# A change to a kernel

A Trainium2 kernel in raw Bass. Each change is traced through the code before it is run; then its result is given, and at the end why.

## The inputs

From the reference program:

~~~python
kernel_name = 'mk_perceiver_d1_seqx_r8_f3d151'
~~~

The reference program's inputs, by name, type and shape:

~~~text
x: float32 [32, 32, 256]
ctx_512: float32 [32, 257, 64]
L0_xattn_Wq: float32 [2048, 256]
L0_xattn_w_kc_q: float32 [16, 128, 192]
L0_xattn_w_kc_kv: float32 [16, 128, 64]
L0_xattn_W_qr: float32 [16, 192, 64]
L0_xattn_W_kr: float32 [16, 64, 64]
L0_xattn_Wo: float32 [256, 2048]
L0_attn_wq_codes: float32 [256, 2048]
L0_attn_wq_scales: float32 [8, 2048]
L0_attn_bq: float32 [2048]
L0_attn_wk_codes: float32 [256, 2048]
L0_attn_wk_scales: float32 [8, 2048]
L0_attn_bk: float32 [2048]
L0_attn_wv_codes: float32 [256, 2048]
L0_attn_wv_scales: float32 [8, 2048]
L0_attn_bv: float32 [2048]
L0_attn_wo_codes: float32 [2048, 256]
L0_attn_wo_scales: float32 [64, 256]
L0_attn_bo: float32 [256]
L0_ffn_router_weight: float32 [64, 256]
L0_ffn_gate_up_proj: float32 [64, 256, 192]
L0_ffn_down_proj: float32 [64, 96, 256]
~~~

## The kernel

This version passes the check below. Parts that the changes do not touch are left out, as marked.

~~~python
import concourse.bass as bass
from concourse import mybir
from contextlib import ExitStack
B, S, D = 32, 32, 256
NL, DC, DQ, R = 257, 64, 192, 64
H, HD = 16, 128
F = H * HD
E, I, TOPK, CAP = 64, 96, 8, 128
P = 128
T = B * S // P
BT = P // S
DCH = D // P
HP = H // 2
ROWS = BT * H * S // P
RB = ROWS // BT
QC = DQ // 2
GH = 4
GROUPS = H // GH
# ... lines 19 to 39 left out
FILL_AT = {3: 28, 8: 16, 12: 110}
SPREAD_AT = {13: 0, 14: 1, 15: 2, 16: 3}
WS = 16.0
STEPS = ROWS + 5
# ... lines 44 to 53 stand in the diff
SLINKS = NLINKS + 5
RLINKS = NLINKS + 11
NB = 8
FREE = 1
def build(nc, x, ctx_in, Wq, kcq, kckv, Wqr, Wkr, Wo_x, codes, scales, bq, bk, bv, bo, rw, gup, dnp,
# ... lines 59 to 62 left out
    with ctx:
        def sb(name, shape, dt=f32):
            return ctx.enter_context(nc.sbuf_tensor(name, shape, dt))
        def sem(name):
            return ctx.enter_context(nc.semaphore(name))
        bank = [ctx.enter_context(nc.psum_tensor(f"bank{n}", [P, 512], f32)) for n in range(8)]
        XE = nc.dram_tensor("expert_rows", [E * CAP, ROW], f32, kind="Internal").ap()
        Y = nc.dram_tensor("pair_rows", [PAIRS, D], f32, kind="Internal").ap()
        ident = sb("ident", [P, P])
        before = sb("before", [P, P], bf16)
# ... lines 73 to 82 left out
        Wh = sb("Wh", [P, 8, 2048], f16)
        Wl = sb("Wl", [P, 8, 2048], f16)
# ... lines 85 to 102 left out
        pr = sb("pr", [P, 2 * RB, NL])
# ... lines 104 to 116 left out
        SPACE = 4 * 2048 + 2 * 256 + 2 * 512 + 2 * 512
        space = sb("space", [P, SPACE])
        at = [0]
        def cut(n, parts=P):
# ... lines 121 to 137 left out
        at[0] = 0
# ... lines 139 to 148 left out
        diag = sb("diag", [P, H, P])
# ... lines 150 to 173 left out
        ring = sb("ring", [P, NB * (DCH * 2 * I + D)])
        gu0 = ring[:, 0:NB * DCH * 2 * I].rearrange("p (n c f) -> p n c f", n=NB, c=DCH)
        dn0 = ring[0:I, NB * DCH * 2 * I:].rearrange("p (n d) -> p n d", n=NB)
        NW1 = NW - NB
        Wlf = Wl[:, :, :].rearrange("p u f -> p (u f)").bitcast(f32)
        gu1 = Wlf[:, 0:NW1 * DCH * 2 * I].rearrange("p (n c f) -> p n c f", n=NW1, c=DCH)
# ... lines 180 to 188 stand in the diff
        hh = Wf[0:I, 1152:1536].rearrange("p (n t) -> p n t", n=NT)
        ye = Wf[:, 1536:1536 + NYE * D].rearrange("p (n d) -> p n d", n=NYE)
        xe = Wf[:, 3584:3584 + NB * ROW].rearrange("p (n d) -> p n d", n=NB)
        picked = Wf[:, 6144:6144 + NT * 2 * TOPK].rearrange("p (n a k) -> p n a k", n=NT, a=2)
        pick = Wf[:, 6200:6200 + NT * 2].rearrange("p (n a) -> p n a", n=NT)
        TBANK = (bank[0], bank[1], bank[6])
        GBANK = (bank[2], bank[3], bank[7])
        etok = sb("etok", [P, NYE], u32)
        ysum = [space[:, n * TOPK * D:(n + 1) * TOPK * D] for n in range(5)]
        ysum += [M[:, :, :].rearrange("p a b -> p (a b)"), N[:, :, :].rearrange("p a b -> p (a b)"),
                 pr[:, :, :].rearrange("p a b -> p (a b)")[:, 0:TOPK * D]]
        x_in, tab_in, rw_in, bias_in, obias_in, ctx_ld, zero_out = (sem(n) for n in (
            "x_in", "tables_in", "router_in", "biases_in", "obias_in", "context_in", "zero_out"))
        pairs_zero = sem("pairs_zero")
        rope_in = [sem("fold_rope_in0"), sem("fold_rope_in1")]
# ... lines 204 to 209 stand in the diff
        pairs_in = [sem(f"pair_rows_in{t}") for t in range(T)]
        scat, h3_free, stored = sem("scattered"), sem("h3_free"), sem("stored")
        consts, iotas, zeroed, pool_link, rw_t, rwT_ready, w_done = (sem(n) for n in (
            "consts", "iotas", "zeroed", "pool_link", "router_transposed", "rwT_ready", "w_done"))
        w_mul, w_high, bv_split = sem("w_dequantised"), sem("w_high"), sem("bv_split")
        f_a, f_b, f_ta, f_td, f_g, f_gd, f_n, f_na, f_q, f_qd, f_m, f_md = (sem(n) for n in (
            "f_rope_transposed", "f_transposed", "f_act_copied", "f_dve_copied", "f_G", "f_G_copied", "f_N", "f_N_copied",
            "f_Q", "f_Q_copied", "f_M", "f_M_copied"))
        xf = [sem("x_filled0"), sem("x_filled1")]
        xd = [sem("x_drained0"), sem("x_drained1")]
        x_high = sem("x_high")
        x_link, r_link, n_link, sT_ready, h1_ready, rope_link, roped, scored, maxed, expd, transposed, pt_ready, summed, last_ready, on_ready = (
            sem(n) for n in ("x_link", "r_link", "n_link", "sT_ready", "h1_ready", "rope_link", "roped", "scored", "maxed", "expd", "transposed",
                             "pt_ready", "summed", "last_ready", "on_ready"))
        sf = [sem("s_filled0"), sem("s_filled1")]
        sd = [sem("s_drained0"), sem("s_drained1")]
        s_high, s_link, h2_ready, shifted, s_expd, diag_ready, h3_ready, top_ready, e_ready, mask_ready, slot_ready = (
            sem(n) for n in ("s_high", "s_link", "h2_ready", "shifted", "s_expd", "diag_ready", "h3_ready", "top_ready",
                             "e_ready", "mask_ready", "slot_ready"))
        e_t, e_tc, e_gu, e_silu, e_h, e_dn, e_ye = (sem(n) for n in (
            "e_transposed", "e_xT_ready", "e_gate_up", "e_silu", "e_hidden", "e_down", "e_out_ready"))
        e_pick, y_link, y_ready = sem("e_picked"), sem("y_link"), sem("y_ready")
        passed = sem("passed")
        def alone(e):
            e.sem_inc(passed, 1)
        block = ctx.enter_context(nc.Block())
        XBANK = (bank[4], bank[5])
        SBANK = (bank[6], bank[7])
        X0_BANK = {"hT": 2, "kt0": 3, "qa": 4, "qb": 6}
        def xbank(name, i):
            if isinstance(i, int) and i == 0 and name in XNEXT:
                return bank[X0_BANK[name]]
# ... lines 242 to 255 left out
        def sbank(name, j):
            name = name[:2] if name[:2] == "wo" else name
            if isinstance(j, int) and j == T - 1 and name in LAST_BANK:
                return bank[LAST_BANK[name]]
            return SBANK[SS.index(name) % 2]
        def high_count(name, i):
            return (i if name in XNEXT else i + 1) * len(XSPLIT) + XSPLIT.index(name) + 1
        def wait_pos(e, sems, pos):
# ... lines 264 to 269 stand in the diff
            return dst, src[DC * parity:DC * parity + DC, :].rearrange("p (c b s) -> p c b s", c=4, b=BT)
        @block.sync
        def _(e):
            def load_fold_first(g):
                half = g % 2
                hs = slice(g * GH, g * GH + GH)
                fs = slice(g * GH * HD, (g + 1) * GH * HD)
                if g >= 2:
                    e.wait_ge(f_a, g - 1)
                for c in range(2):
                    e.dma_start(fqr[half][:, :, c], Wqr[hs, c * QC:(c + 1) * QC, :].rearrange("h q r -> q h r")).then_inc(rope_in[half], 16)
                e.dma_start(fkr[half], Wkr[hs].rearrange("h d r -> d h r")).then_inc(rope_in[half], 16)
                if g >= 2:
                    e.wait_ge(f_b, g - 1)
                e.dma_start(fkq[half], kcq[hs].rearrange("h k q -> k h q")).then_inc(fold_in[half], 16)
                for c in range(DCH):
                    e.dma_start(fWo[half][:, c], Wo_x[c * P:(c + 1) * P, fs].rearrange("p (h k) -> p h k", h=GH)).then_inc(fold_in[half], 16)
            def load_fold_rest(g):
                half = g % 2
                hs = slice(g * GH, g * GH + GH)
                fs = slice(g * GH * HD, (g + 1) * GH * HD)
                if g >= 2:
# ... lines 292 to 318 stand in the diff
                    e.dma_start(C[:, :, c, :], ctx_in[bs, c * P:(c + 1) * P, :].rearrange("b p d -> p b d")).then_inc(ctx_ld, 16)
                e.dma_start(C[:, :, 2, :], ctx_in[bs, 2 * P, :].unsqueeze(0).to_broadcast([P, BT, DC])).then_inc(ctx_ld, 16)
            load_fold_first(0)
            load_fold_rest(0)
# ... lines 323 to 328 stand in the diff
            load_fold_rest(2)
            load_fold_first(3)
# ... lines 331 to 342 stand in the diff
                e.dma_start(dn[n], dnp[bass.ds(ex, 1)].rearrange("o i d -> i (o d)")).then_inc(ew_in[n], 16)
            def load_rows(ex, n):
                e.dma_start(xe[:, n], XE[bass.ds(ex * CAP, CAP), :]).then_inc(xe_in[n], 16)
            def blank(n):
                e.dma_start(XE.rearrange("(e c) d -> c e d", c=CAP)[:, 8 * n:8 * n + 8],
                            h3[:, :].unsqueeze(1).to_broadcast([P, 8, ROW])).then_inc(zero_out, 16)
            def blank_pairs(n):
                a = n * (PAIRS // 8)
                e.dma_start(Y[a:a + PAIRS // 8, :].rearrange("(a p) d -> p a d", p=P),
                            zrow[:, :].unsqueeze(1).to_broadcast([P, PAIRS // 8 // P, D])).then_inc(pairs_zero, 16)
# ... lines 353 to 385 left out
        def _(e):
            links = [0]
            def link(ins):
                links[0] += 1
                ins.then_inc(pool_link, 1)
                e.wait_ge(pool_link, links[0])
            link(e.memset(ident[:, :], 0.0))
            e.affine_select(out=ident[:, :], in_=ident[:, :], compare_op=ALU.not_equal, fill=1.0, base=0,
                            pattern=[[-1, P]], channel_multiplier=1).then_inc(consts, 1)
            link(e.memset(ones16[:, :], 1.0))
            e.affine_select(out=before[:, :], in_=ones16[:, :], compare_op=ALU.is_gt, fill=0.0, base=0,
                            pattern=[[1, P]], channel_multiplier=-1).then_inc(consts, 1)
            link(e.iota(iota_i[:, :], pattern=[[1, E]], base=0, channel_multiplier=0))
            link(e.tensor_copy(iota_e[:, :], iota_i[:, :]))
            e.tensor_scalar(slot0[:, :], iota_e[:, :], float(CAP), float(-NOSLOT), ALU.mult, ALU.add).then_inc(iotas, 1)
            link(e.iota(pair_i[:, :], pattern=[[1, TOPK]], base=0, channel_multiplier=TOPK))
            link(e.tensor_copy(pair0[:, :], pair_i[:, :]))
            link(e.memset(zrow[:, :], 0.0))
            link(e.memset(h3[:, 0:D + 2 * TOPK], 0.0))
            e.memset(topf, -1.0).then_inc(iotas, 1)
            e.wait_ge(tab_in, 16 * 2)
            def rope_products(i):
                if not isinstance(i, int) or i > 0:
                    e.wait_ge(roped, i * (2 * BT))
                e.wait_ge(ctx_ld, i * 48 + 48)
                half = DC // 2
                e.tensor_tensor(Ct[:, :, :, 0:half], C[:, :, :, half:DC],
                                sinT[:, :, 0:half].unsqueeze(1).to_broadcast([P, BT, 3, half]), ALU.mult).then_inc(rope_link, 1)
                e.tensor_tensor(Ct[:, :, :, half:DC], C[:, :, :, 0:half],
                                sinT[:, :, half:DC].unsqueeze(1).to_broadcast([P, BT, 3, half]), ALU.mult).then_inc(rope_link, 1)
                e.wait_ge(rope_link, i * 3 + 2)
                e.tensor_tensor(C[:, :, :, :], C[:, :, :, :],
                                cosT[:, :, :].unsqueeze(1).to_broadcast([P, BT, 3, DC]), ALU.mult).then_inc(rope_link, 1)
            def rope_sums(i, b):
                e.wait_ge(rope_link, i * 3 + 3)
                if not isinstance(i, int) or i > 0:
# ... lines 422 to 425 left out
            def last_rows(i, b):
# ... lines 427 to 429 left out
                e.tensor_tensor(On[:, b % 2], Cr[:, b, 2, 0, :].unsqueeze(1).to_broadcast([P, RB, DC]),
                                pr[:, RB * (b % 2):RB * (b % 2) + RB, NL - 1:NL].to_broadcast([P, RB, DC]),
                                ALU.mult).then_inc(last_ready, 1)
# ... lines 433 to 438 left out
            def scattered(j):
                e.wait_ge(scat, j * (16 * TOPK) + 16 * TOPK)
                e.sem_inc(h3_free, 1)
            rope_products(0)
            for b in range(BT):
# ... lines 444 to 450 stand in the diff
                if m is not None and m >= 1:
                    scatter(m - 1, (4, 5))
                if not last:
                    rope_products(i + 1)
                if m is not None and m >= 1:
                    scatter(m - 1, (6, 7))
                for b in range(BT):
# ... lines 458 to 460 left out
                    if i == 0:
                        for r, u in TILE_PARTS.items():
# ... lines 463 to 471 left out
            e.wait_ge(w_done, PARTS)
            e.memset(diag[:, :, :], 0.0).then_inc(zeroed, 1)
# ... lines 474 to 490 left out
        def _(e):
            e.dma_start(rwr, rw).then_inc(rw_in, 16)
            for n, bias in enumerate((bq, bk, bv)):
                e.dma_start(brows[H * n:H * n + H, :], bias.rearrange("(h p) -> h p", p=P)).then_inc(bias_in, 16)
            e.dma_start(obias[:, :], bo.unsqueeze(0).to_broadcast([P, D])).then_inc(obias_in, 16)
            e.dma_start(cosT[:, :, :], rope_cos).then_inc(tab_in, 16)
# ... lines 497 to 503 stand in the diff
                e.wait_ge(xf[bk_], need)
                if name == "hT":
                    dst, s = h1T[:, :, :], src[:, 0:D].rearrange("p (c t) -> p c t", c=DCH)
                elif name in ("qa", "qb"):
                    for n in range(2):
                        dst, s = q_halves(name, n, n, src)
                        ins = e.copy(dst, s)
                    ins.then_inc(x_high, 1)
                    return
                elif name[:2] == "kt":
                    e.copy(KTh[:, int(name[2]) % 2, 0:NL], src[:, 0:NL]).then_inc(x_high, 1)
# ... lines 515 to 518 left out
                e.copy(dst, s).then_inc(xd[bk_], 1)
            def exp_row(i, r):
                e.wait_ge(maxed, i * ROWS + r + 1)
                if r % RB == 0:
# ... lines 523 to 525 left out
                    elif not isinstance(i, int) or i > 0:
                        e.wait_ge(on_ready, i * BT + (b - 1))
                s = r % (2 * RB)
                e.activation(pr[:, s, :], bank[r % 2][:, 0:NL], ACT.Exp, bias=nmax[:, s:s + 1],
                             accum_out=rsum[:, s:s + 1]).then_inc(expd, 1)
            def copy_row(i, r):
# ... lines 532 to 534 left out
                e.copy(pT[:, r % 2], bank[2][:, 0:2 * P].rearrange("p (c t) -> p c t", c=2)).then_inc(pt_ready, 1)
            def s_use(name, j):
                bk_, need = spos(name, j)
                src = sbank(name, j)
                if name == "rT":
                    e.wait_ge(sf[bk_], need)
                    e.copy(h3T, src[:, 0:D].rearrange("p (c t) -> p c t", c=DCH)).then_inc(sd[bk_], 1)
                elif name == "hT":
                    e.wait_ge(sf[bk_], need)
                    e.copy(h2h, src[:, 0:D].rearrange("p (c t) -> p c t", c=DCH)).then_inc(s_high, 1)
                elif name[0] == "v":
                    e.wait_ge(sf[bk_], need)
                    e.mul(V[:, 512 * int(name[1]):512 * int(name[1]) + 512], src[:, :], 1.0 / WS).then_inc(sd[bk_], 1)
                elif name[:2] == "pv":
                    e.wait_ge(sf[bk_], need)
                    g = int(name[2])
                    e.copy(oTh[:, 4 * g:4 * g + 4, :], src[:, :].rearrange("p (h t) -> p h t", h=4)).then_inc(s_high, 1)
                elif name == "sc":
# ... lines 553 to 557 left out
            def spread(j, q):
                e.wait_ge(sT_ready, j + 1)
                qs = slice(32 * q, 32 * q + 32)
                e.copy(diag[qs, :, qs], sT[qs]).then_inc(diag_ready, 1)
# ... lines 562 to 586 left out
            for g in range(GROUPS):
                e.wait_ge(f_b, g + 1)
                for p in range(2):
                    e.copy(fkqT[:, 2 * p:2 * p + 2], bank[p][0:QC, :].rearrange("p (h c d) -> p h c d", h=2, c=2)).then_inc(f_ta, 1)
                for p in range(2):
                    e.copy(fWoT[:, 2 * p:2 * p + 2], bank[5 + p][:, :].rearrange("p (h d) -> p h d", h=2)).then_inc(f_ta, 1)
                if g == GROUPS - 1:
                    e.sem_inc(x_high, XSPLIT.index("kt0"))
# ... lines 595 to 597 left out
                e.copy(N[:, 2 * g:2 * g + 2, :], bank[5][:, :].rearrange("p (c d) -> p c d", c=2)).then_inc(f_na, 1)
# ... lines 599 to 609 left out
            def expert_copy(ex):
                e.wait_ge(e_t, ex + 1)
                e.copy(xeT[:, ex % NT], TBANK[ex % NT][:, 0:D].rearrange("p (c t) -> p c t", c=DCH)).then_inc(e_tc, 1)
# ... lines 613 to 620 left out
        def _(e):
            e.memset(count[:, :], 0.0).then_inc(zeroed, 1)
            e.wait_ge(rw_t, 1)
            e.tensor_copy(rwT[:, :, :], bank[7][:, 0:DCH * E].rearrange("p (c n) -> p c n", c=DCH)).then_inc(rwT_ready, 1)
            e.tensor_copy(bqk[:, :, :], bank[7][:, P:P + 2 * H].rearrange("p (n h) -> p n h", n=2)).then_inc(rwT_ready, 1)
            e.tensor_copy(bvT[:, :], bank[7][:, P + 2 * H:P + 3 * H]).then_inc(rwT_ready, 1)
            done = {}
            LINKS = {"x": (x_link, XLINKS), "s": (s_link, SLINKS), "r": (r_link, RLINKS), "n": (n_link, 0)}
            def link(ins, which, base):
                done[which] = done.get(which, 0) + 1
                s, n = LINKS[which]
                ins.then_inc(s, 1)
                e.wait_ge(s, base * n + done[which])
            def root_guess(var, y, t, which, base):
                link(e.tensor_scalar(var, var, 1e-5, None, ALU.add), which, base)
                link(e.tensor_scalar(t.bitcast(u32), var.bitcast(u32), 1, None, ALU.logical_shift_right), which, base)
                link(e.tensor_scalar(y.bitcast(u32), t.bitcast(u32), -1.0, float(0x5f3759df), ALU.mult, ALU.add), which, base)
            def root_steps(var, y, t, which, base, steps):
                c = 1.0
                for n in range(NEWTON):
                    if n in steps:
                        link(e.tensor_scalar(t, y, y, var, ALU.mult, ALU.mult), which, base)
                        if n < NEWTON - 1:
                            link(e.scalar_tensor_tensor(y, t, -3.0 * c * c, y, ALU.add, ALU.mult), which, base)
                        else:
                            link(e.tensor_scalar(t, t, -0.5 / c ** 3, 1.5 / c, ALU.mult, ALU.add), which, base)
                            link(e.tensor_tensor(y, t, y, ALU.mult), which, base)
                    c = -2.0 * c ** 3
            def all_stats(half):
                if half == 0:
# ... lines 651 to 656 left out
                else:
# ... lines 658 to 661 left out
                    for _ in range(NEWTON):
                        link(e.tensor_tensor(t, y, y, ALU.mult), "n", 0)
                        link(e.scalar_tensor_tensor(t, t, -0.5, var, ALU.mult, ALU.mult), "n", 0)
                        link(e.scalar_tensor_tensor(y, t, 1.5, y, ALU.add, ALU.mult), "n", 0)
# ... lines 666 to 671 stand in the diff
                    e.tensor_copy(fqrT[:, 2 * p:2 * p + 2], bank[2 + p][0:R, 0:4 * QC].rearrange("p (h c d) -> p h c d", h=2, c=2)).then_inc(f_td, 1)
                e.tensor_copy(fkrT, bank[4][0:R, 0:GH * DC].rearrange("p (h d) -> p h d", h=GH)).then_inc(f_td, 1)
            def norm_stats(t, which, base, st, mv):
                src = X[:, bass.ds(t, 1), :].rearrange("p o d -> p (o d)")
                alone(e)
                link(e.bn_stats(st[:, :], src), which, base)
                alone(e)
                link(e.bn_aggr(mv[:, :], st[:, :]), which, base)
# ... lines 680 to 682 left out
            def norm_apply(dst, t, which, base, mv, rs, ready):
                src = X[:, bass.ds(t, 1), :].rearrange("p o d -> p (o d)")
                root_steps(mv[:, 1:2], rs[:, 0:1], rs[:, 1:2], which, base, range(1, NEWTON))
                e.tensor_scalar(dst[:, 0:D], src, mv[:, 0:1], rs[:, 0:1], ALU.subtract, ALU.mult).then_inc(ready, 1)
            def x_low(name, i):
# ... lines 688 to 690 left out
                if name[:2] == "kt":
                    b = int(name[2]) % 2
                    ins = e.tensor_tensor(KTl[:, b, 0:NL], src[:, 0:NL], KTh[:, b, 0:NL], ALU.subtract)
                else:
                    for n in range(2):
                        high, s = q_halves(name, n, n, src)
                        ins = e.tensor_tensor(q_halves(name, n, 1 - n, src)[0], s, high, ALU.subtract)
                ins.then_inc(xd[bk_], 1)
            def max_row(i, r):
                e.wait_ge(scored, i * ROWS + r + 1)
                s = r % (2 * RB)
                e.tensor_reduce(nmax[:, s:s + 1], bank[r % 2][:, 0:NL], AX.X, ALU.max, negate=True).then_inc(maxed, 1)
            def normalise(i, b):
                e.wait_ge(summed, i * ROWS + RB * (b + 1))
                e.wait_ge(last_ready, i * BT + b + 1)
                link(e.tensor_tensor(On[:, b % 2], bank[3][:, 0:RB * DC].rearrange("p (r d) -> p r d", r=RB),
                                     On[:, b % 2], ALU.add), "x", i)
                s = RB * (b % 2)
                link(e.reciprocal(rinv[:, s:s + RB], rsum[:, s:s + RB]), "x", i)
                e.tensor_tensor(On[:, b % 2], On[:, b % 2], rinv[:, s:s + RB].unsqueeze(2).to_broadcast([P, RB, DC]),
                                ALU.mult).then_inc(on_ready, 1)
# ... lines 712 to 718 left out
            def softmax_sum(j):
                e.wait_ge(s_expd, j + 1)
                link(e.tensor_reduce(ssum[:, :], sS, AX.X, ALU.add), "s", j)
# ... lines 722 to 725 left out
            def s_use(name, j):
                bk_, need = spos(name, j)
                src = sbank(name, j)
                if name[0] in "qk":
                    e.wait_ge(sf[bk_], need)
                    g, w = int(name[1]), int(name[0] == "k")
                    e.scalar_tensor_tensor((qS, kS)[w][:, 4 * g:4 * g + 4, :], src[:, :].rearrange("p (h t) -> p h t", h=4), 1.0 / WS,
                                           bqk[:, w, 4 * g:4 * g + 4].unsqueeze(2).to_broadcast([P, 4, P]), ALU.mult, ALU.add).then_inc(sd[bk_], 1)
                elif name == "sc":
# ... lines 735 to 737 left out
                    e.tensor_tensor(sS, s3, smax[:, :].unsqueeze(2).to_broadcast([P, H, S]), ALU.subtract).then_inc(sd[bk_], 1)
                    e.wait_ge(sd[bk_], need + FREE)
                    e.nop().then_inc(shifted, 1)
                elif name == "hT":
                    e.wait_ge(s_high, j * 5 + 1)
                    e.tensor_tensor(h2l, src[:, 0:D].rearrange("p (c t) -> p c t", c=DCH), h2h, ALU.subtract).then_inc(sd[bk_], 1)
                elif name[:2] == "pv":
                    g = int(name[2])
                    e.wait_ge(s_high, j * 5 + g + 2)
                    e.tensor_tensor(oTl[:, 4 * g:4 * g + 4, :], src[:, :].rearrange("p (h t) -> p h t", h=4),
                                    oTh[:, 4 * g:4 * g + 4, :], ALU.subtract).then_inc(sd[bk_], 1)
                elif name == "log":
# ... lines 750 to 754 left out
                    e.tensor_scalar(ntop[:, :], top[:, 0:1], -1.0, None, ALU.mult).then_inc(top_ready, 1)
                    link(e.max_index(topi[:, :], top[:, :], lg[:, :]), "r", j)
                elif name == "pos":
                    e.wait_ge(sf[bk_], need)
                    link(e.tensor_tensor(sv[:, :], src[:, 0:E], slot0[:, :], ALU.add), "r", j)
                    e.scalar_tensor_tensor(sv2[:, :], src[:, 0:E], float(CAP), sv[:, :], ALU.is_lt, ALU.mult).then_inc(sd[bk_], 1)
# ... lines 761 to 776 left out
            def place(j):
                link(e.tensor_tensor(oh2, oh, sv2[:, :].unsqueeze(1).to_broadcast([P, TOPK, E]), ALU.mult), "r", j)
                link(e.tensor_reduce(slotf[:, :], oh2, AX.X, ALU.add), "r", j)
                e.tensor_scalar(slot[:, :], slotf[:, :], float(NOSLOT), None, ALU.add).then_inc(slot_ready, 1)
            def self_out(j):
# ... lines 782 to 785 left out
                e.scalar_tensor_tensor(src2, src[:, 0:D], 1.0 / WS, src2, ALU.mult, ALU.add).then_inc(sd[bk_], 1)
                e.wait_ge(sd[bk_], need + FREE)
                norm_stats(j, "r", j, st2, mv2)
            def add_obias(j):
                src2 = X[:, bass.ds(j, 1), :].rearrange("p o d -> p (o d)")
                e.wait_ge(h2_ready, j + 1)
                link(e.tensor_tensor(src2, src2, obias[:, :], ALU.add), "s", j)
            def obias_out():
# ... lines 794 to 796 left out
                e.scalar_tensor_tensor(obias[:, :], SBANK[bk_][:, 0:D], 1.0 / WS, obias[:, :], ALU.mult, ALU.add).then_inc(sd[bk_], 1)
# ... lines 798 to 801 left out
            def spread(j, q):
                e.wait_ge(sT_ready, j + 1)
                qs = slice(32 * q, 32 * q + 32)
                e.tensor_copy(diag[qs, :, qs], sT[qs]).then_inc(diag_ready, 1)
            def next_h1(i):
                e.tensor_scalar(h1[:, :], X[:, bass.ds(i, 1), :].rearrange("p o d -> p (o d)"),
                                mv0[:, bass.ds(i, 1), 0:1].rearrange("p o d -> p (o d)"), rs0[:, 0, bass.ds(i, 1)],
                                ALU.subtract, ALU.mult).then_inc(h1_ready, 1)
            def tile(i, j, m, last=False):
# ... lines 811 to 816 left out
                for r in range(STEPS):
                    if i is not None:
# ... lines 819 to 822 left out
                        for name in X_LOW_AT.get(r, ()):
                            if name not in XNEXT:
                                x_low(name, i)
                            elif not last:
                                x_low(name, i + 1)
# ... lines 828 to 834 stand in the diff
                    if j is not None and r == 1:
                        norm_apply(h2, j, "s", j, mv1, rs1, h2_ready)
                    if isinstance(j, int) and j == 0 and r == 4:
                        obias_out()
# ... lines 839 to 874 left out
                assert i is None or done["x"] == XLINKS, done
                assert j is None or done["s"] == SLINKS, done
                assert m is None or done["r"] == RLINKS, done
            rope_copies(0)
            for g in range(GROUPS):
                left = list(range(PART0[g], PART0[g + 1]))
                e.wait_ge(f_g, g + 1)
                e.tensor_copy(fG, bank[7][0:QC, :].rearrange("p (h c d) -> p h c d", h=GH, c=2)).then_inc(f_gd, 1)
                if g < GROUPS - 1:
# ... lines 884 to 890 left out
                e.tensor_copy(fQ, bank[0][:, 0:GH * DC].rearrange("p (h d) -> p h d", h=GH)).then_inc(f_qd, 1)
                if len(left) > 1:
                    part_mul(left.pop(0))
                e.wait_ge(f_m, g + 1)
                e.tensor_copy(M[:, :, GH * DC * g:GH * DC * (g + 1)], bank[7][:, :].rearrange("p (c n) -> p c n", c=DCH)).then_inc(f_md, 1)
# ... lines 896 to 902 left out
            e.sem_inc(h3_free, FREE)
# ... lines 904 to 907 left out
            e.tensor_tensor(bvl[:, :], bvT[:, :], bvh[:, :], ALU.subtract).then_inc(bv_split, 1)
# ... lines 909 to 918 left out
            def choose(ex):
                n = ex % NB
                e.wait_ge(xe_in[n], 16 * (ex // NB + 1))
                e.scalar_tensor_tensor(picked[:, ex % NT], xe[:, n, D + 2 * TOPK:ROW].unsqueeze(1).to_broadcast([P, 2, TOPK]), float(ex),
                                       xe[:, n, D:D + 2 * TOPK].rearrange("p (a k) -> p a k", a=2), ALU.is_equal, ALU.mult).then_inc(e_pick, 1)
# ... lines 924 to 926 left out
            def weighted(ex):
# ... lines 928 to 933 left out
                e.tensor_scalar(ye[:, m], bank[4 + ex % 2][:, 0:D], pick[:, ex % NT, 0:1], None, ALU.mult).then_inc(e_ye, 1)
            for ex in range(E):
                e.wait_ge(e_silu, ex + 1)
                e.tensor_tensor(hh[:, ex % NT], sg[:, ex % NT], GBANK[ex % NT][0:I, P:2 * P], ALU.mult).then_inc(e_h, 1)
# ... lines 938 to 951 left out
        def _(e):
            for s in (xd[0], xd[1], sd[0], sd[1]):
                e.sem_inc(s, FREE)
# ... lines 955 to 959 left out
            e.transpose(bank[7][:, P:P + 3 * H], brows, ident[0:3 * H, 0:3 * H]).then_inc(rw_t, 1)
# ... lines 961 to 1017 left out
            def score_row(i, r):
# ... lines 1019 to 1026 left out
                e.matmul(bank[r % 2][:, 0:NL], Q, KTl[:, b % 2, 0:NL], start=False, stop=True).then_inc(scored, 1)
# ... lines 1028 to 1042 left out
            def s_use(name, j):
# ... lines 1044 to 1071 left out
                elif name == "sc":
                    wait_pos(e, sd, spos("k3", j))
                    for h in range(H):
                        for q in range(4):
                            qs = slice(32 * q, 32 * q + 32)
                            ins = e.matmul(dst[qs, h * S:(h + 1) * S], qS[:, h, qs], kS[:, h, qs], start=True, stop=True, tile_position=(0, 32 * q))
                elif name[0] == "v":
                    o = 512 * int(name[1])
                    ins = split(dst[:, :], [(h2h[:, k, :], h2l[:, k, :], Wh[:, 4 + k, o:o + 512], Wl[:, 4 + k, o:o + 512])
                                            for k in range(DCH)])
                elif name[:2] == "pv":
                    e.wait_ge(diag_ready, j * 4 + 4)
                    wait_pos(e, sd, spos("v3", j))
                    for n in range(4):
                        h = 4 * int(name[2]) + n
                        ins = e.matmul(dst[:, n * P:(n + 1) * P], V[:, h * HD:(h + 1) * HD], diag[:, h, :], start=True, stop=True)
                elif name[:2] == "wo":
# ... lines 1089 to 1091 left out
                    ins = split(dst[:, 0:D], [(oTh[:, h, :], oTl[:, h, :], Wh[:, 6 + h // 8, (h % 8) * D:(h % 8 + 1) * D],
                                               Wl[:, 6 + h // 8, (h % 8) * D:(h % 8 + 1) * D]) for h in range(a, a + 4)],
                                first=a == 0, last=a == 12)
                elif name == "log":
# ... lines 1096 to 1098 left out
                elif name == "pos":
# ... lines 1100 to 1104 left out
            def fill(n):
                for _ in range(n):
                    e.matmul(bank[3][:, 0:256], KTh[:, 0, 0:P], KTh[:, 1, 0:256], start=True, stop=True)
            def obias_sum(name):
                bk_, need = spos("wo", -1)
                dst = SBANK[bk_]
                if name == "wo0":
                    e.wait_ge(sd[bk_], need - 1 + FREE)
                    e.wait_ge(w_done, PARTS)
                    e.wait_ge(bv_split, 2)
                a = 4 * int(name[2])
                ins = split(dst[:, 0:D], [(bvh[:, h:h + 1].to_broadcast([P, P]), bvl[:, h:h + 1].to_broadcast([P, P]),
                                           Wh[:, 6 + h // 8, (h % 8) * D:(h % 8 + 1) * D],
                                           Wl[:, 6 + h // 8, (h % 8) * D:(h % 8 + 1) * D]) for h in range(a, a + 4)],
                            first=a == 0, last=a == 12)
                if name == "wo3":
                    ins.then_inc(sf[bk_], 1)
            def skip(name, j):
                bk_, need = spos(name, j)
# ... lines 1124 to 1129 stand in the diff
                e.sem_inc(xf[bk_], 1)
                e.sem_inc(xd[bk_], 1)
            def tile(i, j, m, last=False):
                def uses(names):
                    for name in names:
# ... lines 1135 to 1137 left out
                        elif name[:2] == "wo" and isinstance(j, int) and j == 0:
                            obias_sum(name)
                        elif name not in ("wo0", "wo1", "wo2") and (j is not None or m is not None):
                            skip(name, m + 1 if j is None else j - 1)
                for r in range(STEPS):
# ... lines 1143 to 1148 stand in the diff
                            sum_row(i, r - 3)
                        if isinstance(i, int) and i == 0 and r == 2:
                            for name in XS[XS.index("qb") + 1:]:
                                x_skip(name, -1)
                        for name in X_AT.get(r, ()):
                            if name not in XNEXT:
                                x_use(name, i)
                            elif not last:
# ... lines 1157 to 1166 left out
            for g in range(GROUPS):
# ... lines 1168 to 1170 left out
                for h in range(GH):
                    for c in range(2):
                        ins = e.matmul(bank[7][0:QC, (2 * h + c) * DC:(2 * h + c + 1) * DC], fqrT[:, h, c, :], fkrT[:, h, :], start=True, stop=True)
                ins.then_inc(f_g, 1)
                if g < GROUPS - 1:
# ... lines 1176 to 1181 left out
                for h in range(GH):
                    for c in range(2):
                        ins = e.matmul(bank[0][:, h * DC:(h + 1) * DC], fkqT[:, h, c, :], fG[:, h, c, :], start=c == 0, stop=c == 1)
                ins.then_inc(f_q, 1)
                e.wait_ge(rest_in[g % 2], 32 * (g // 2) + 32)
                for h in range(GH):
                    q = DC * (h % 2)
                    ins = e.matmul(bank[5][q:q + DC, (h // 2) * D:(h // 2 + 1) * D], fkv[g % 2][:, h, :], fWoT[:, h, :], start=True, stop=True)
                ins.then_inc(f_n, 1)
                e.wait_ge(f_qd, g + 1)
                for h in range(GH):
                    for c in range(DCH):
                        ins = e.matmul(bank[7][:, c * 256 + h * DC:c * 256 + (h + 1) * DC], fWq[g % 2][:, h, c * P:(c + 1) * P], fQ[:, h, :], start=True, stop=True)
                ins.then_inc(f_m, 1)
                if g < GROUPS - 1:
                    transposes(g + 1)
            e.wait_ge(f_md, GROUPS)
            e.wait_ge(f_na, GROUPS)
# ... lines 1200 to 1222 left out
            def expert_down(ex):
# ... lines 1224 to 1226 left out
                e.matmul(bank[4 + ex % 2][:, 0:D], hh[:, ex % NT], dn[ex % NW], start=True, stop=True).then_inc(e_dn, 1)
# ... lines 1228 to 1269 left out
~~~

## The check

Each version is built for the chip and then run in the instruction-level simulator with its race detector on. The run must end, and the outputs must be finite and agree with the reference within bounds. A version can fail by a data race, a semaphore race, a deadlock, NaN or inf, wrong values, a read of memory that it has not written, or a refusal by the build. The simulator fills memory that was never written with NaN and refuses most reads of bytes that still belong to an earlier tile.

## Change 1, to the kernel above

~~~diff
--- before.py
+++ after.py
@@ -44,10 +44,10 @@
 PARTS = 16
 FOLD_PARTS = (0, 0, 2, 3)
 PART0 = [sum(FOLD_PARTS[:g]) for g in range(GROUPS + 1)]
-TILE_PARTS = dict(zip((0, 2, 3, 5, 6, 8, 9, 11, 12, 14, 15), range(PART0[GROUPS], PARTS)))
-NPB = 6
-BUFFER = [u % 3 for u in range(PART0[GROUPS])]
-BUFFER += [(PART0[GROUPS] % 3 + n) % NPB for n in range(PARTS - PART0[GROUPS])]
+TILE_PARTS = dict(zip((2, 3, 4, 5, 7, 8, 9, 11, 12, 13, 15), range(PART0[GROUPS], PARTS)))
+NPB = 3
+BUFFER = [u % NPB for u in range(PART0[GROUPS])]
+LATE = PART0[GROUPS]
 NEWTON = 3
 NLINKS = 6 + 2 * NEWTON
 XLINKS = 2 * BT
@@ -180,9 +180,13 @@
         dn1 = Wlf[0:I, NW1 * DCH * 2 * I:NW1 * (DCH * 2 * I + D)].rearrange("p (n d) -> p n d", n=NW1)
         gu = [gu0[:, n] if n < NB else gu1[:, n - NB] for n in range(NW)]
         dn = [dn0[:, n] if n < NB else dn1[:, n - NB] for n in range(NW)]
-        parts = [t.rearrange("p (n f) -> p n f", n=2) for t in (
-            ring[:, 0:2048], ring[:, 2048:4096],
-            diag[:, :, :].rearrange("p a b -> p (a b)"), space[:, 0:2048], space[:, 2048:4096], space[:, 4096:6144])]
+        dflat = diag[:, :, :].rearrange("p a b -> p (a b)")
+        parts = [t.rearrange("p (n f) -> p n f", n=2) for t in (ring[:, 0:2048], ring[:, 2048:4096], dflat)]
+        late = [dflat[:, 0:1024], dflat[:, 1024:2048]] + [space[:, 1024 * n:1024 * n + 1024] for n in range(8)] + [ring[:, 0:1024]]
+        assert len(late) == PARTS - LATE
+        raw = [pr[0:96, :, :].rearrange("p a b -> p (a b)")[:, 0:1024], ring[0:96, 4096:5120]]
+        scale3 = Wl[0:96, 7, :].bitcast(bf16).rearrange("p (n f) -> p n f", n=2)
+        sel = Wh[0:96, 7, 1024:2048].bitcast(bf16).rearrange("p (j m) -> p j m", m=32)
         Wf = Wh[:, :, :].rearrange("p u f -> p (u f)").bitcast(f32)
         xeT = Wf[:, 0:768].rearrange("p (n c t) -> p n c t", n=NT, c=DCH)
         sg = Wf[0:I, 768:1152].rearrange("p (n t) -> p n t", n=NT)
@@ -204,6 +208,9 @@
         fold_in = [sem("fold_in0"), sem("fold_in1")]
         rest_in = [sem("fold_rest_in0"), sem("fold_rest_in1")]
         w_in = [sem(f"w_in{n}") for n in range(NPB)]
+        late_in = [sem(f"late_codes_in{n}") for n in range(PARTS - LATE)]
+        scales_in, scales_split, sc_ready, sc_used = (sem(n) for n in (
+            "scales_in", "scales_split", "scales_spread", "scales_used"))
         ew_in = [sem(f"expert_weights_in{n}") for n in range(NW)]
         xe_in = [sem(f"expert_rows_in{n}") for n in range(NB)]
         ye_out = [sem(f"expert_out{n}") for n in range(NYE)]
@@ -264,6 +271,10 @@
             e.wait_ge(sems[pos[0]], pos[1] + (FREE if sems in (xd, sd) else 0))
         def part_of(w, u):
             return w[:, u // 2, 1024 * (u % 2):1024 * (u % 2) + 1024]
+        def part_buffer(u):
+            return parts[BUFFER[u]][:, 0] if u < LATE else late[u - LATE]
+        def scale_rows(u):
+            return 16 * (u // 4 % 2) + (4 * (u % 4) if u // 4 == 3 else 8 * (u % 2) + 4 * (u % 4 // 2))
         def q_halves(name, parity, half, src):
             a = 4 * (name == "qb")
             dst = q2[parity][DC * half:DC * half + DC, :, a:a + 4, :].rearrange("p b c s -> p c b s")
@@ -292,27 +303,32 @@
                     e.wait_ge(f_m, g - 1)
                 e.dma_start(fkv[half], kckv[hs].rearrange("h k d -> k h d")).then_inc(rest_in[half], 16)
                 e.dma_start(fWq[half], Wq[fs, :].rearrange("(h k) d -> k h d", h=GH)).then_inc(rest_in[half], 16)
+            def load_codes(u, to, here):
+                w, c, o = u // 4, u % 4 // 2, 1024 * (u % 2)
+                if w < 3:
+                    e.dma_start(to, codes[w][c * P:(c + 1) * P, o:o + 1024]).then_inc(here, 16)
+                else:
+                    e.dma_start(to.rearrange("p (h d) -> p h d", h=4),
+                                codes[w].rearrange("(h p) d -> p h d", p=P)[:, 4 * (u % 4):4 * (u % 4) + 4]).then_inc(here, 16)
             def load_part(u):
                 n = BUFFER[u]
                 if n in BUFFER[:u]:
                     e.wait_ge(w_done, max(v for v in range(u) if BUFFER[v] == n) + 1)
-                elif n >= 3:
-                    e.wait_ge(f_m, GROUPS)
                 w, c, o = u // 4, u % 4 // 2, 1024 * (u % 2)
                 to, here = parts[n], w_in[n]
-                if w < 3:
-                    e.dma_start(to[:, 0], codes[w][c * P:(c + 1) * P, o:o + 1024]).then_inc(here, 16)
-                    for q in range(4):
-                        e.dma_start(to[32 * q:32 * q + 32, 1],
-                                    scales[w][4 * c + q:4 * c + q + 1, o:o + 1024].to_broadcast([32, 1024])).then_inc(here, 16)
-                else:
-                    hs = slice(4 * (u % 4), 4 * (u % 4) + 4)
-                    e.dma_start(to[:, 0].rearrange("p (h d) -> p h d", h=4),
-                                codes[w].rearrange("(h p) d -> p h d", p=P)[:, hs]).then_inc(here, 16)
-                    for q in range(4):
-                        e.dma_start(to[32 * q:32 * q + 32, 1].rearrange("p (h d) -> p h d", h=4),
-                                    scales[w].rearrange("(h q) d -> q h d", q=4)[q:q + 1, hs].to_broadcast([32, 4, D])
-                                    ).then_inc(here, 16)
+                load_codes(u, to[:, 0], here)
+                for q in range(4):
+                    e.dma_start(to[32 * q:32 * q + 32, 1],
+                                scales[w][4 * c + q:4 * c + q + 1, o:o + 1024].to_broadcast([32, 1024])).then_inc(here, 16)
+            def load_scales(s):
+                for w in range(3):
+                    for o in range(2):
+                        a = 32 * s + 16 * (w % 2) + 8 * o
+                        e.dma_start(raw[w // 2][a:a + 8, :], scales[w][:, 1024 * o:1024 * o + 1024]).then_inc(scales_in, 16)
+                for n in range(4):
+                    a = 32 * s + 16 + 4 * n
+                    e.dma_start(raw[1][a:a + 4, :].rearrange("p (h d) -> p h d", h=4),
+                                scales[3].rearrange("(a h q) d -> a q h d", h=4, q=4)[n]).then_inc(scales_in, 16)
             def load_context(i):
                 bs = bass.ds(i * BT, BT)
                 for c in range(2):
@@ -323,6 +339,8 @@
             load_context(0)
             load_fold_first(1)
             load_fold_rest(1)
+            for s in range(3):
+                load_scales(s)
             load_fold_first(2)
             e.dma_start(X[:, :, :], x.rearrange("(t p) d -> p t d", p=P)).then_inc(x_in, 16)
             load_part(0)
@@ -331,12 +349,18 @@
             load_part(1)
             load_fold_rest(3)
             load_part(2)
-            for u in range(3, 6):
+            for u in range(3, LATE):
                 load_part(u)
+            e.wait_ge(w_done, 3)
+            for n in range(2):
+                load_codes(LATE + n, late[n], late_in[n])
             e.wait_ge(roped, 2 * BT)
             load_context(1)
-            for u in range(6, PARTS):
-                load_part(u)
+            e.wait_ge(f_m, GROUPS)
+            for n in range(2, 10):
+                load_codes(LATE + n, late[n], late_in[n])
+            e.wait_ge(w_done, 4)
+            load_codes(PARTS - 1, late[10], late_in[10])
             e.wait_ge(w_done, PARTS)
             def load_expert(ex, n):
                 e.dma_start(gu[n], gup[bass.ds(ex, 1)].rearrange("o (c p) f -> p (o c) f", p=P)).then_inc(ew_in[n], 16)
@@ -444,7 +468,20 @@
                 rope_sums(0, b)
             def part_low(u):
                 e.wait_ge(w_high, u + 1)
-                e.tensor_tensor(part_of(Wl, u), parts[BUFFER[u]][:, 0], part_of(Wh, u), ALU.subtract).then_inc(w_done, 1)
+                e.tensor_tensor(part_of(Wl, u), part_buffer(u), part_of(Wh, u), ALU.subtract).then_inc(w_done, 1)
+            for s in range(3):
+                qs = slice(32 * s, 32 * s + 32)
+                link(e.tensor_copy(sel[qs], ident[qs, qs].unsqueeze(2).to_broadcast([32, 32, 32])))
+            e.wait_ge(scales_in, 16 * 30)
+            mid, low = slice(32, 64), slice(64, 96)
+            for n in range(2):
+                link(e.tensor_copy(scale3[:, n], raw[n]))
+                link(e.tensor_tensor(raw[n], raw[n], scale3[:, n], ALU.subtract))
+                link(e.tensor_copy(scale3[mid, n], raw[n][mid]))
+                link(e.tensor_copy(scale3[low, n], raw[n][low]))
+                link(e.tensor_tensor(raw[n][low], raw[n][low], scale3[low, n], ALU.subtract))
+                link(e.tensor_copy(scale3[low, n], raw[n][low]))
+            e.sem_inc(scales_split, 1)
             for u in range(PART0[GROUPS]):
                 part_low(u)
             def tile(i, m, last=False):
@@ -497,7 +534,7 @@
             e.dma_start(sinT[:, :, :], rope_sin).then_inc(tab_in, 16)
             def part_high(u):
                 e.wait_ge(w_mul, u + 1)
-                e.copy(part_of(Wh, u), parts[BUFFER[u]][:, 0]).then_inc(w_high, 1)
+                e.copy(part_of(Wh, u), part_buffer(u)).then_inc(w_high, 1)
             def x_use(name, i):
                 bk_, need = xpos(name, i)
                 src = xbank(name, i)
@@ -666,6 +703,15 @@
             def part_mul(u):
                 e.wait_ge(w_in[BUFFER[u]], 80 * BUFFER[:u + 1].count(BUFFER[u]))
                 e.scalar_tensor_tensor(parts[BUFFER[u]][:, 0], parts[BUFFER[u]][:, 0], WS, parts[BUFFER[u]][:, 1], ALU.mult, ALU.mult).then_inc(w_mul, 1)
+            def late_mul(u):
+                n = u - LATE
+                e.wait_ge(late_in[n], 16)
+                for half in range(2):
+                    hs = slice(512 * half, 512 * half + 512)
+                    e.wait_ge(sc_ready, 2 * n + half + 1)
+                    ins = e.scalar_tensor_tensor(late[n][:, hs], late[n][:, hs], WS, bank[6 + half][:, :], ALU.mult, ALU.mult).then_inc(sc_used, 1)
+                e.wait_ge(sc_used, 2 * n + 2)
+                e.sem_inc(w_mul, 1)
             def rope_copies(g):
                 e.wait_ge(f_a, g + 1)
                 for p in range(2):
@@ -828,7 +874,7 @@
                         if r == 8 and not last:
                             next_h1(i + 1)
                         if isinstance(i, int) and i == 0 and r in TILE_PARTS:
-                            part_mul(TILE_PARTS[r])
+                            late_mul(TILE_PARTS[r])
                     if j is not None and r == 0:
                         x_out(j)
                         norm_root("s", j, mv1, rs1)
@@ -1124,6 +1170,16 @@
                 e.wait_ge(sd[bk_], need - 1 + FREE)
                 e.sem_inc(sf[bk_], 1)
                 e.sem_inc(sd[bk_], 1)
+            def spread_scales(u):
+                n = u - LATE
+                j = scale_rows(u)
+                if n == 0:
+                    e.wait_ge(scales_split, 1)
+                for half in range(2):
+                    if n:
+                        e.wait_ge(sc_used, 2 * n + half - 1)
+                    e.matmul(bank[6 + half][:, :], sel[:, j:j + 4, :].rearrange("p j m -> p (j m)"),
+                             scale3[:, u // 8, 512 * half:512 * half + 512], start=True, stop=True).then_inc(sc_ready, 1)
             def x_skip(name, i):
                 bk_, need = xpos(name, i)
                 e.wait_ge(xd[bk_], need - 1 + FREE)
@@ -1143,6 +1199,8 @@
                     if i is not None:
                         if r < ROWS:
                             score_row(i, r)
+                        if isinstance(i, int) and i == 0 and r in TILE_PARTS:
+                            spread_scales(TILE_PARTS[r])
                         if 2 <= r <= ROWS + 1:
                             transpose_row(i, r - 2)
                         if 3 <= r <= ROWS + 2:
~~~

### Trace

1. Hunks in order.
 - Constants: TILE_PARTS keys move to 2,3,4,5,7,8,9,11,12,13,15. NPB drops from 6 to 3, and LATE = 0+0+2+3 = 5.
 - Buffers: `parts` keeps ring 0:4096 and `dflat`. `late` has 2+8+1 = 11 slices in diag, space and ring. `raw` overlays pr and ring 4096:5120, `scale3` overlays Wl unit 7, `sel` overlays Wh unit 7 upper half.
 - Semaphores: 11 `late_in`, four scale semaphores, three fewer `w_in`.
 - Helpers `part_buffer` and `scale_rows`.
 - Sync: `load_codes`, `load_scales`, a new load order.
 - Pool: builds `sel`, then splits scales into three bf16 terms.
 - Act: `part_high` uses `part_buffer`.
 - DVE: `late_mul` replaces `part_mul` in tile 0.
 - PE: `spread_scales` into banks 6 and 7 after `score_row`.

2. Shapes. ROWS = 4·16·32/128 = 16, RB = 4. A pr row has 8·257 = 2056 floats, so 1024 fit. The ring is 8·(384+256) = 5120 floats, so 4096:5120 ends exactly at its end. Space is 10752 floats and 0:8192 fits. `sel` is 1024 two-byte values = 32·32. `scale3` is 2048 = 2·1024. The bitcasts keep the element size. No SBUF is added.

3. Do the scale rows match? `load_scales` puts matrix w<3, half o at local row `16 * (w % 2) + 8 * o`, with row 4c+q inside. `scale_rows(5)`: w=1, c=0, o=1 gives 16+8 = 24, right. u=6: c=1, o=0 gives 16+4 = 20, right. u=10: w=2, c=1, o=0 gives 4 in `raw[1]`, and `u // 8` = 1. u=15: 16+12 = 28, and the load with n=3 wrote row 16+12+q with columns (h d), the layout in which `load_codes` lays the codes. All agree.

4. Is the spread arithmetic exact enough? `sel[k,j,m]` is 1 where k mod 32 = j. The flat stationary operand of 4·32 = 128 columns sends row j+m//32 to partition m and adds three blocks. Block 0 holds bf16(raw). After the first subtraction the mid block holds bf16 of the rest, and the low block holds bf16 after a second subtraction. That is about 24 bits in all. The other products are 0 times finite data; all 96 rows are loaded. The matmul has K=96, N=512 in one bank, both operands bf16, `start=True`. Values close.

5. Pool hazards. `sel` reads `ident[qs, qs]`, whose `affine_select` has no linked wait. The next instruction is `link(e.memset(ones16...))`. By the Trainium skill each Q7 core begins the next instruction only after its share of the previous one, and completion needs all eight cores; the linked wait therefore covers the earlier write too. Each split instruction is linked. `scales_in` has 3·(6+4) = 30 DMAs, and the wait is for 16·30, the full total. Closed.

6. Can Act's `exp_row(0,0)` write pr while Pool still splits `raw[0]`? PE waits for `scales_split` only at r=2, after scores 0 and 1, so that wait does not order it. Another chain does. BUFFER = 0,1,2,0,1, so `load_part(3)` waits for w_done ≥ 1. That comes from `part_low(0)`, which Pool issues after the linked splits. DVE's `part_mul(3)` waits for `w_in[0]` ≥ 160 in fold group 3, ahead of `max_row(0,0)` on the same strict FIFO queue. `exp_row` waits for `maxed`. So the split ends first.

7. Reuse of the overlays. `scale3[:,0]` is Wl[:,7,0:1024], overwritten by part 14's low; its readers are u ≤ 7, earlier PE matmuls. `scale3[:,1]` and `sel` go under part 15, after w_mul 16, which follows both sc_ready increments of n=10. Matmuls complete in order. Part 14 writes Wh[:,7,0:1024], not `sel`. Closed.

8. Code buffers. `late[0]` and `late[1]` cover parts[2], which only part 2 uses; the wait w_done ≥ 3 retires it. `late[10]` is ring 0:1024, used by parts 0 and 3; w_done ≥ 4 retires both. Space 0:8192 is loaded after f_m = GROUPS, the last fold matmul; 6144:8192 is new. The printed fold readers are PE operands up to that matmul. The cut lines that place buffers there are left out. Diag is cleared and expert data loaded only after w_done = 16.

9. Semaphore counts. PE for n=1 waits sc_used ≥ 1 then ≥ 2, for n=10 ≥ 19 then ≥ 20: exactly the earlier reads of that bank. DVE waits sc_ready 1,2 for n=0 and 21,22 for n=10. `sc_used` reaches 2n+2 before `sem_inc(w_mul, 1)`, so Act reads a completed buffer. Each `late_in` has one DMA of 16. `w_in` still sees five DMAs, 80, per use, and the second use waits on w_done.

10. Bank 6 also holds `"qb": 6` for i=0. Might the first spread overwrite it before DVE's low part reads it? The spread follows `score_row(0,2)`. Each 128-query row takes four of the eight head positions of one parity, so batch 0's four rows cover both groups, and any pairwise order has needed qb by r=2. The wait inside `score_row` is left out, but the passing data needs it. Bank 7's last fold reader increments f_md, and PE waits for `f_md, GROUPS`. In tile 1, h2 is ready only after tile 0's DVE work, and `obias_sum` waits for w_done = PARTS, so banks 6 and 7 are free by then.

11. Deadlock? PE at r waits on DVE reads from an earlier TILE_PARTS step; DVE at r waits on PE at r, placed before the sums of that step. Sync's new waits, w_done 3 and 4, are met in the fold; roped 8 precedes the split on Pool. `load_scales` has no wait. Act and Pool placement inside tile 0 is partly left out but follows the same table in rising order. No cycle appears.

12. `late_mul` has one PSUM input and one SBUF input, legal by the Trainium skill; Pool touches only SBUF. The riskiest access is pr as scale staging, closed by `part_mul(3)` waiting on `w_in[0]`. What remains is unseen layout of space and unit 7. The forecast is a pass.

Verdict before the run: it passes the check (chance of passing: 80 in 100).

### Result

The version passed the check. It also gave the right result on a Trainium2 chip.

## Why change 1 passed

A near version failed with a data race:

~~~text
RaceCondition: Serialization hazard (Pool instruction with Q7 core 0 reading SBUF partitions 64-79 then Pool instruction with Q7 core 4 reading SBUF partitions 64-79): the earlier instruction is Pool instruction #37 and engine Pool is only synchronized with Pool instructions through #36 when the current instruction issues; two Q7 cores both reading, or both writing, the same 16 SBUF partitions at the same time can corrupt data and hang the Pool engine (seen on trn2 hardware). Make the Pool engine wait for the earlier instruction's completion before it issues the current one.
Earlier instruction:
[cut]
~~~

From that version to this one:

~~~diff
--- before.py
+++ after.py
@@ -45,5 +45,5 @@
 FOLD_PARTS = (0, 0, 2, 3)
 PART0 = [sum(FOLD_PARTS[:g]) for g in range(GROUPS + 1)]
-TILE_PARTS = dict(zip((2, 3, 5, 6, 8, 9, 11, 12, 14, 15, 17), range(PART0[GROUPS], PARTS)))
+TILE_PARTS = dict(zip((2, 3, 4, 5, 7, 8, 9, 11, 12, 13, 15), range(PART0[GROUPS], PARTS)))
 NPB = 3
 BUFFER = [u % NPB for u in range(PART0[GROUPS])]
@@ -481,5 +481,6 @@
                 link(e.tensor_copy(scale3[low, n], raw[n][low]))
                 link(e.tensor_tensor(raw[n][low], raw[n][low], scale3[low, n], ALU.subtract))
-                e.tensor_copy(scale3[low, n], raw[n][low]).then_inc(scales_split, 1)
+                link(e.tensor_copy(scale3[low, n], raw[n][low]))
+            e.sem_inc(scales_split, 1)
             for u in range(PART0[GROUPS]):
                 part_low(u)
@@ -1174,5 +1175,5 @@
                 j = scale_rows(u)
                 if n == 0:
-                    e.wait_ge(scales_split, 2)
+                    e.wait_ge(scales_split, 1)
                 for half in range(2):
                     if n:
~~~

The easiest place to break is the Pool split of the scales, where consecutive instructions start at partitions 0, 32 and 64. Pool cores count from an operand's start partition, so core 0 reads partitions 64-79 in `e.tensor_copy(scale3[low, n], raw[n][low])`, while core 4 reads them in an instruction that starts at 0. The message gives the rule: two Q7 cores must not read, or write, the same 16 partitions at once. The GPSIMD page does not state this rule: it says that consecutive Pool instructions are no barrier between cores, and warns of stale reads of partitions that another core wrote.

In the near version the last low copy only did `.then_inc(scales_split, 1)`, and Pool did not wait for it before it issued the next instruction. For n=0 the next instruction is `e.tensor_copy(scale3[:, n], raw[n])` with n=1, over partitions 0 to 95: likely the reported pair, as the message is cut. For n=1 the next one is `part_low(0)`, over all partitions, equally unguarded there.

Here the last copy is `link(e.tensor_copy(scale3[low, n], raw[n][low]))`, so `e.wait_ge(pool_link, links[0])` holds Pool until it completes. `e.sem_inc(scales_split, 1)` then follows that wait and signals finished data, so PE's `e.wait_ge(scales_split, 1)` suffices.

The trace in hindsight. The forecast was right. Step 5 decided it, with "Each split instruction is linked." It considered only cores working on their own shares and never the core map shifting with the start partition, so it closed this risk without naming it; step 12 called the `pr` staging riskiest instead. Step 10 rested on the omitted body of `score_row` and on a guess at head positions; step 8 on omitted `space` readers; step 11 on omitted Act and Pool placement. The simulator pass settles those orders for this check, and the separate chip run gave the right result.

To carry over. When a Pool sequence mixes operands that start at different partitions, check that Pool itself waits for each instruction, or drains, before the next one with another start touches the same partitions; a semaphore that only another engine waits on does not order Pool unless a chain of waits leads back to Pool.
